# A change to a kernel

A Trainium2 kernel in Tile for eight cores. Each change is traced through the code before it is run; then its result is given, and at the end why.

## The inputs

From the reference program:

~~~python
kernel_name = 'mk_sandwich_d1_jaxref_r4_e3824c'
~~~

The reference program's inputs, by name, type and shape, before any split over the cores:

~~~text
L0_attn_x: bfloat16 [8, 1024, 512]
L0_attn_w_project: bfloat16 [1536, 512]
L0_attn_w_out: bfloat16 [512, 512]
L0_ffn_gate_w: bfloat16 [512, 64]
L0_ffn_bias: bfloat16 [64]
L0_ffn_w_gate: bfloat16 [64, 512, 192]
L0_ffn_w_up: bfloat16 [64, 512, 192]
L0_ffn_w_down: bfloat16 [64, 192, 512]
L0_ffn_ws_gate: bfloat16 [512, 192]
L0_ffn_ws_up: bfloat16 [512, 192]
L0_ffn_ws_down: bfloat16 [192, 512]
~~~

## The kernel

This version passes the check below. Parts that the changes do not touch are left out, as marked.

~~~python
import itertools
import ml_dtypes
import numpy as np
import concourse.bass as bass
from concourse import mybir
from concourse.kernels.custom_comms.mesh import (
    tile_mesh_allgather_device,
    tile_mesh_alltoall_device,
)
F32 = mybir.dt.float32
F16 = mybir.dt.float16
BF = mybir.dt.bfloat16
I32 = mybir.dt.int32
ALU = mybir.AluOpType
AF = mybir.ActivationFunctionType
AX = mybir.AxisListType
GROUPS = [list(range(8))]
CAP = 96
TAKE = (6, 6, 6, 4, 3, 2)
EPS = 1e-5
def input_shard_spec():
    cores = ("core_a", "core_b", "hbm")
    return {
        "L0_attn_x": (None, cores, None),
        "L0_ffn_w_gate": (cores, None, None),
        "L0_ffn_w_up": (cores, None, None),
        "L0_ffn_w_down": (cores, None, None),
    }
def _tables():
    i = np.arange(128)
    big = np.zeros((128, 4, 128), np.float32)
    big[:, 0] = np.eye(128)
    big[:, 1] = (i[:, None] <= i[None, :]).astype(np.float32)
    big[:, 2] = (i[:, None] < i[None, :]).astype(np.float32)
    big[:, 3, 0] = i
    big[:, 3, 64:128] = np.arange(64)[None, :] * CAP + 1
    pid = np.zeros((8, 16), np.float32)
    pid[:, 0:8] = np.eye(8)
    pid[:, 8:16] = (np.arange(8)[:, None] * 8 + np.arange(8)[None, :]) * 64
    iot = np.zeros((128, 144), np.float32)
    iot[:, 0:CAP] = np.arange(CAP)[None, :]
    iot[:, 96] = i * 128.0
    return big.reshape(128, 512), pid, np.eye(64, dtype=np.float16), iot.astype(np.float16)
def kernel(tc, ins, outs):
# ... lines 45 to 56 left out
    X2 = nc.dram_tensor("x2_rows", [8, 8, 128, 512], F16)
    CUM = nc.dram_tensor("cum_rows", [64, 64, 128], F16)
    YE = nc.dram_tensor("ye_rows", [8, 8, CAP, 512], BF)
    pid = nc.sync.partition_id()
    from contextlib import ExitStack
    with ExitStack() as es:
        pool = lambda **kw: es.enter_context(tc.tile_pool(**kw))
        cst = pool(name="cst", bufs=1)
        big = pool(name="big", bufs=3)
        ew = pool(name="ew", bufs=1)
        wk = pool(name="wk", bufs=2)
        sm = pool(name="sm", bufs=2)
        ptp = pool(name="ptp", bufs=3)
        gp = pool(name="gp", bufs=4)
        ps_s = pool(name="ps_s", bufs=2, space=bass.MemoryType.PSUM)
        ps_a = pool(name="ps_a", bufs=1, space=bass.MemoryType.PSUM)
        ps_m = pool(name="ps_m", bufs=2, space=bass.MemoryType.PSUM)
        def misc(shape, dt, name):
            return ps_m.tile(shape, dt, name=name, tag="misc")
        x_sb = cst.tile([128, 8, 512], BF, name="x_sb")
# ... lines 77 to 79 left out
                in_=x_in[2 * p : 2 * p + 2].rearrange("b t h -> t b h"),
            )
        t16 = cst.tile([128, 3, 128], F16, name="t16")
        nc.scalar.dma_start(out=t16[:], in_=d_b16[:, :].rearrange("p (a b) -> p a b", a=3))
        tbf = cst.tile([128, 128], BF, name="tbf")
        nc.scalar.dma_start(out=tbf[:], in_=d_bbf[:, :])
        wq_nat = cst.tile([64, 3, 512], BF, name="wq_nat")
        nc.scalar.dma_start(
            out=wq_nat[:],
            in_=w_project[:, :].rearrange("(t r) h -> r t h", t=3)[bass.ds(nc.scalar.partition_id() * 64, 64)],
        )
        wo_nat = cst.tile([128, 4, 512], BF, name="wo_nat", tag="wohsh")
        nc.scalar.dma_start(out=wo_nat[:], in_=w_out[:, :].rearrange("(a p) d -> p a d", p=128))
        t32 = cst.tile([128, 128], F32, name="t32")
        iot = cst.tile([128, 144], F16, name="iot")
        id16, tri_inc, tri_str = t16[:, 0, :], t16[:, 1, :], t16[:, 2, :]
        tri_lt = tri_str
        idbf = tbf[:, :]
        iota_p, e96 = t32[:, 0:1], t32[:, 64:128]
        pidt = cst.tile([128, 16], F32, name="pidt")
        esel = cst.tile([64, 8], F16, name="esel")
        bias_t = cst.tile([128, 64], BF, name="bias_t")
        gw = cst.tile([128, 4, 64], BF, name="gw")
        wsg = cst.tile([128, 4, 2, 192], BF, name="wsg")
        wsd = cst.tile([96, 2, 512], BF, name="wsd")
        def late_loads():
            nc.sync.dma_start(out=gw[:], in_=ins["L0_ffn_gate_w"][:, :].rearrange("(c p) e -> p c e", p=128))
            nc.sync.dma_start(out=bias_t[:], in_=ins["L0_ffn_bias"][:].partition_broadcast(128))
            nc.sync.dma_start(out=wsg[:, :, 0, :], in_=ins["L0_ffn_ws_gate"][:, :].rearrange("(c p) f -> p c f", p=128))
            nc.sync.dma_start(out=wsg[:, :, 1, :], in_=ins["L0_ffn_ws_up"][:, :].rearrange("(c p) f -> p c f", p=128))
            nc.sync.dma_start(out=t32[:], in_=d_big[:, 384:512])
            nc.sync.dma_start(out=iot[:], in_=d_iot[:, :])
            nc.sync.dma_start(out=pidt[:], in_=d_pid[bass.ds(pid, 1), :].partition_broadcast(128).rearrange("p a b -> p (a b)"))
            nc.sync.dma_start(out=esel[:], in_=d_eye[:, bass.ds(pid * 8, 8)])
            nc.sync.dma_start(out=wsd[:], in_=ins["L0_ffn_ws_down"][:, :].rearrange("(a p) d -> p a d", p=96))
        ones16 = cst.tile([128, 32], F16, name="ones16")
        nc.vector.memset(ones16[:], 1.0)
        zeros64 = cst.tile([64, 16], F32, name="zeros64")
        nc.vector.memset(zeros64[:], 0.0)
        mhalf = cst.tile([128, 2], F32, name="mhalf")
        nc.gpsimd.memset(mhalf[:], -0.5)
        rcs = cst.tile([128, 8, 16], F32, name="rcs")
        XT = [big.tile([128, 8, 1024], F16, name=f"xt{p}", tag="big") for p in range(4)]
        def rstd_of(mv, n, name, pool_pow=False):
            r = sm.tile([128, n, 1], F32, name=name)
# ... lines 125 to 128 left out
            v = sm.tile([128, n, 1], F32, name=name + "_v")
            t = sm.tile([128, n, 1], F32, name=name + "_t")
            nc.vector.tensor_scalar_add(out=v[:], in0=mv[:, :, 1:2], scalar1=EPS)
            ri = r[:].bitcast(I32)
            nc.vector.tensor_scalar(out=ri, in0=v[:].bitcast(I32), scalar1=1, scalar2=None, op0=ALU.logical_shift_right)
            nc.vector.tensor_scalar(out=ri, in0=ri, scalar1=-1.0, scalar2=float(0x5F1FFFF9), op0=ALU.mult, op1=ALU.add)
            for c2, c1_ in ((0.703952253, 0.703952253 * 2.38924456), (0.5, 1.5)):
# ... lines 136 to 139 left out
        def stats(srcs, name, pool_pow=False):
            n = len(srcs)
            st = sm.tile([128, n, 6], F32, name=name + "_st")
            mv = sm.tile([128, n, 2], F32, name=name + "_mv")
            for b in range(n):
                nc.vector.bn_stats(out=st[:, b, :], in_=srcs[b])
                nc.vector.bn_aggr(out=mv[:, b, :], in_=st[:, b, :])
            return mv, rstd_of(mv, n, name + "_rs", pool_pow)
        def ln1_stats(lo, hi):
            st = sm.tile([128, hi - lo, 6], F32, name=f"l1s{lo}", bufs=1)
            mv = sm.tile([128, hi - lo, 2], F32, name=f"l1m{lo}", bufs=1)
            for b in range(lo, hi):
                nc.vector.bn_stats(out=st[:, b - lo, :], in_=x_sb[:, b, :])
                nc.vector.bn_aggr(out=mv[:, b - lo, :], in_=st[:, b - lo, :])
            return mv, rstd_of(mv, hi - lo, f"l1r{lo}")
        def ln1(p, mv, rs, o):
            xn = wk.tile([128, 2, 512], F16, name="xn", tag="h16", bufs=2)
            tp = misc([128, 2, 4, 128], F16, "xtp")
            mine = wk.tile([128, 2, 512], F16, name="mine", bufs=2)
            for b in range(2):
                nc.vector.tensor_scalar(
                    out=xn[:, b, :], in0=x_sb[:, 2 * p + b, :], scalar1=mv[:, o + b, 0:1], scalar2=rs[:, o + b, :],
                    op0=ALU.subtract, op1=ALU.mult,
                )
                for c in range(4):
                    nc.tensor.transpose(tp[:, b, c, :], xn[:, b, c * 128 : (c + 1) * 128], id16)
            nc.scalar.copy(mine[:, 0], tp[:, 0].rearrange("p c t -> p (c t)"))
            nc.vector.tensor_copy(mine[:, 1], tp[:, 1].rearrange("p c t -> p (c t)"))
            tile_mesh_allgather_device(
                tc, XT[p][:], mine[:].rearrange("p b f -> p (b f)"), "R p f -> S p R f", replica_groups=GROUPS, stream="x"
            )
        wT = cst.tile([128, 4, 3, 64], BF, name="wT")
        woT = cst.tile([128, 8, 512], BF, name="woT")
        def prep_weights():
            tp = misc([128, 4, 3, 64], BF, "wtp")
            for c in range(4):
                for t in range(3):
                    nc.tensor.transpose(tp[:, c, t, :], wq_nat[:, t, c * 128 : (c + 1) * 128], idbf[0:64, 0:64])
            nc.scalar.copy(wT[:], tp[:])
        def prep_wout():
            for r2 in range(4):
                tp = misc([128, 2, 4, 128], BF, "wotp")
                for i in range(2):
                    r = 2 * r2 + i
                    for o in range(4):
                        for half in range(2):
                            nc.tensor.transpose(
                                tp[64 * half : 64 * half + 64, i, o, :],
                                wo_nat[:, o, r * 64 : (r + 1) * 64], idbf,
                            )
                nc.vector.tensor_copy(
                    woT[:, 2 * r2 : 2 * r2 + 2, :], tp[:].rearrange("p i o t -> p i (o t)")
                )
        def qkv(p, res):
            xv = XT[p][:].rearrange("p r (b c t) -> p r b c t", b=2, c=4)
            qk = [wk.tile([128, 1024], F16, name=f"qk{t}") for t in range(2)]
            v = wk.tile([128, 2, 8, 64], F16, name="v")
            res.extend(qk + [v])
            def proj(t, half):
                ps = misc([128, 512], F32, "qkps")
                for c in range(4):
                    for b in range(2):
                        nc.tensor.matmul(
                            ps[64 * b : 64 * b + 64, :], lhsT=wT[:, c, t, :],
                            rhs=xv[:, 4 * half : 4 * half + 4, b, c, :],
                            start=(c == 0), stop=(c == 3),
                        )
                nc.scalar.copy(qk[t][:, half * 512 : (half + 1) * 512], ps[:])
            proj(0, 0)
            yield
            proj(1, 0)
            yield
            for half in range(2):
                ps = misc([128, 2, 4, 64], F32, "vps")
                for b in range(2):
                    for r in range(4):
                        for c in range(4):
                            nc.tensor.matmul(
                                ps[:, b, r, :], lhsT=xv[:, 4 * half + r, b, c, :], rhs=wT[:, c, 2, :],
                                start=(c == 0), stop=(c == 3),
                            )
                nc.vector.tensor_copy(v[:, :, 4 * half : 4 * half + 4], ps[:])
                yield
            proj(0, 1)
            yield
            proj(1, 1)
            yield
        def attention(p, res, oXs):
            qT, kT, v = res
            oT = wk.tile([128, 1024], F16, name="oT", bufs=1)
            steps = [(qc, j) for qc in range(2) for j in range(4 * qc + 4)]
            acc = {}
            def scores(qc, j):
                q0 = max(128 * j, 512 * qc)
                w = 512 * (qc + 1) - q0
                pt = ptp.tile([128, 4, 512], F16, name="pt")
                for pr in range(2):
                    s_ps = ps_s.tile([128, 2, 512], F32, name="s_ps")
# ... lines 238 to 253 left out
            def values(qc, j, pt, c0, w):
                last = 4 * qc + 3
                if j == 0:
                    acc["o"] = ps_a.tile([128, 512], F32, name="o_ps")
                    acc["l"] = ps_a.tile([128, 512], F32, name="l_ps")
# ... lines 259 to 272 left out
                if j == last:
                    lt = wk.tile([128, 16, 32], F32, name="lt", tag="f32")
# ... lines 275 to 277 left out
                    rb = wk.tile([128, 16, 32], F32, name="rb", tag="f32")
                    nc.vector.tensor_copy(rb[:], rc.to_broadcast([128, 16, 32]))
                    rl = wk.tile([128, 512], F32, name="rl", tag="f32")
# ... lines 281 to 292 left out
            oX = wk.tile([128, 8, 128], F16, name="oX", bufs=1)
# ... lines 294 to 297 left out
        def attention_safe(p, res, oXs):
            qT, kT, v = res
            oT = wk.tile([128, 1024], F16, name="oT", bufs=1)
            scale = float(1.0 / np.sqrt(32.0))
            for qc in range(2):
                o_ps = ps_a.tile([128, 512], F32, name="o_ps")
                l_ps = ps_a.tile([128, 512], F32, name="l_ps")
                for bh in range(4):
                    hs = slice(32 * bh, 32 * bh + 32)
                    for qt in range(4):
                        q0 = 512 * qc + 128 * qt
                        n = q0 // 128 + 1
                        s_ps = ps_s.tile([128, 2, 512], F32, name="s_ps")
# ... lines 311 to 321 left out
                        nm = sm.tile([128, 1], F32, name="nm")
                        nc.vector.tensor_reduce(out=nm[:], in_=sv[:, 0 : 128 * n], axis=AX.X, op=ALU.max)
                        nc.vector.tensor_scalar(out=nm[:], in0=nm[:], scalar1=-scale, scalar2=None, op0=ALU.mult)
                        pn = ptp.tile([128, 4, 512], F16, name="pn", tag="pt")
# ... lines 326 to 346 left out
                rl = wk.tile([128, 512], F32, name="rl", tag="f32")
# ... lines 348 to 350 left out
            oX = wk.tile([128, 8, 128], F16, name="oX", bufs=1)
            tile_mesh_alltoall_device(
                tc, oX[:], oT[:].rearrange("p (s t) -> p s t", s=8), replica_groups=GROUPS, stream="o"
            )
            oXs.append(oX)
        t_sb = cst.tile([128, 8, 512], F32, name="t_sb")
        c1 = cst.tile([128, 8], F32, name="c1")
        inc = cst.tile([64, 64], F32, name="inc")
        exc = cst.tile([64, 64], F32, name="exc")
        slot_i = cst.tile([128, 8, 6], I32, name="slot_i")
        w_k = cst.tile([128, 8, 6], F32, name="w_k")
        kf = cst.tile([128, 8, 8], F32, name="kf")
        def post(p, oXs, xo, routed):
            oX = oXs[0]
            aps = [misc([128, 512], F32, "a_ps") for _ in range(2)]
            for r in range(8):
                for b in range(2):
                    nc.tensor.matmul(
                        aps[b][:], lhsT=oX[64 * b : 64 * b + 64, r, :], rhs=woT[64 * b : 64 * b + 64, r, :],
                        start=(r == 0), stop=(r == 7),
                    )
            mv, rs = stats([a[:] for a in aps], "l2", p < 2)
            nc.vector.tensor_tensor(
                out=c1[:, 2 * p : 2 * p + 2].unsqueeze(2), in0=mv[:, :, 0:1], in1=rs[:], op=ALU.mult
            )
            for b in range(2):
                nc.vector.scalar_tensor_tensor(
                    out=t_sb[:, 2 * p + b, :], in0=aps[b][:], scalar=rs[:, b, :], in1=x_sb[:, 2 * p + b, :],
                    op0=ALU.mult, op1=ALU.add,
                )
            yield from norm2(p, xo, routed)
        def norm2(p, xo, routed):
            mv2, rs2 = stats([t_sb[:, 2 * p + b, :] for b in range(2)], "l3", p < 2)
            xn2 = wk.tile([128, 2, 512], F16, name="xn2", tag="h16", bufs=2)
# ... lines 385 to 393 left out
            yield -4
            tp = misc([128, 4, 2, 128], F16, "x2tp")
            for b in range(2):
                for c in range(4):
                    nc.tensor.transpose(tp[:, c, b, :], xn2[:, b, c * 128 : (c + 1) * 128], id16)
            xn2T = wk.tile([128, 4, 2, 128], F16, name="xn2T", bufs=1)
            nc.vector.tensor_copy(xn2T[:], tp[:])
            xo.append(xn2T)
            yield -1
        def router(p, xo, ro):
            xn2T = xo[0]
            lg = misc([128, 2, 64], F32, "lg")
            for b in range(2):
                for c in range(4):
                    nc.tensor.matmul(lg[:, b, :], lhsT=xn2T[:, c, b, :], rhs=gw[:, c, :], start=(c == 0), stop=(c == 3))
            sc = sm.tile([128, 2, 64], F32, name="sc")
            nc.scalar.activation(out=sc[:], in_=lg[:], func=AF.Tanh, scale=0.5)
            nc.vector.tensor_scalar(out=sc[:], in0=sc[:], scalar1=0.5, scalar2=0.5, op0=ALU.mult, op1=ALU.add)
            sb = sm.tile([128, 2, 64], F32, name="sb")
            nc.vector.tensor_tensor(out=sb[:], in0=sc[:], in1=bias_t[:].unsqueeze(1).to_broadcast([128, 2, 64]), op=ALU.add)
            g4 = sb[:].rearrange("p b (g i) -> p (b g) i", i=8)
            hi1 = sm.tile([128, 16, 4], F32, name="hi1")
            lo1 = sm.tile([128, 16, 4], F32, name="lo1")
            V = nc.vector.tensor_tensor
            V(out=hi1[:], in0=g4[:, :, 0:4], in1=g4[:, :, 4:8], op=ALU.max)
            V(out=lo1[:], in0=g4[:, :, 0:4], in1=g4[:, :, 4:8], op=ALU.min)
            n = 4
            hi, lo = hi1, lo1
            while n > 1:
                n //= 2
                h2 = sm.tile([128, 16, n], F32, name=f"hi_{n}")
                l2 = sm.tile([128, 16, n], F32, name=f"lo_{n}")
                m2 = sm.tile([128, 16, n], F32, name=f"mi_{n}")
                V(out=h2[:], in0=hi[:, :, 0:n], in1=hi[:, :, n : 2 * n], op=ALU.max)
                V(out=m2[:], in0=hi[:, :, 0:n], in1=hi[:, :, n : 2 * n], op=ALU.min)
                V(out=l2[:], in0=lo[:, :, 0:n], in1=lo[:, :, n : 2 * n], op=ALU.max)
                V(out=l2[:], in0=l2[:], in1=m2[:], op=ALU.max)
                hi, lo = h2, l2
            gs = sm.tile([128, 2, 8], F32, name="gs")
            V(out=gs[:].rearrange("p b g -> p (b g)").unsqueeze(2), in0=hi[:], in1=lo[:], op=ALU.add)
            cmp = sm.tile([128, 2, 8, 8], F32, name="cmp")
            V(
# ... lines 436 to 438 left out
            pen = sm.tile([128, 2, 8], F32, name="pen")
            nc.vector.tensor_reduce(out=pen[:].unsqueeze(3), in_=cmp[:], axis=AX.X, op=ALU.add)
            nc.vector.tensor_scalar(out=pen[:], in0=pen[:], scalar1=3.5, scalar2=-1e30, op0=ALU.is_gt, op1=ALU.mult)
            tmp = sm.tile([128, 2, 64], F32, name="tmp")
            V(
                out=tmp[:].rearrange("p b (g i) -> p (b g) i", i=8), in0=g4,
                in1=pen[:].rearrange("p b g -> p (b g)").unsqueeze(2).to_broadcast([128, 16, 8]), op=ALU.add,
            )
            top = sm.tile([128, 2, 8], F32, name="top")
            for b in range(2):
                nc.vector.max(out=top[:, b, :], in_=tmp[:, b, :])
            sel = sm.tile([128, 2, 64], F16, name="sel")
            V(out=sel[:], in0=tmp[:], in1=top[:, :, 5:6].to_broadcast([128, 2, 64]), op=ALU.is_ge)
            yield -3
            cps = misc([64, 2, 128], F32, "cps")
            for b in range(2):
                nc.tensor.matmul(cps[:, b, :], lhsT=sel[:, b, :], rhs=tri_inc, start=True, stop=True)
            cum = sm.tile([64, 2, 128], F16, name="cum")
            nc.vector.tensor_copy(cum[:], cps[:])
            cumX = sm.tile([64, 8, 256], F16, name="cumX", bufs=1)
            tile_mesh_allgather_device(
                tc, cumX[:], cum[:].rearrange("p b t -> p (b t)"), "R p f -> S p R f", replica_groups=GROUPS, stream="c"
            )
            ro.append((sc, sel, tmp, top, cumX))
            yield -3
        def totals(p, ro):
            cumX = ro[0][4]
            V = nc.vector.tensor_tensor
            cv = cumX[:].rearrange("p r (b t) -> p b r t", b=2)
            for b in range(2):
                nc.sync.dma_start(out=CUM[:, 16 * p + 8 * b : 16 * p + 8 * b + 8, :], in_=cv[:, b])
            tot = sm.tile([64, 16], F32, name="tot")
            nc.vector.tensor_copy(tot[:].rearrange("p (b r) -> p b r", b=2), cv[:, :, :, 127])
            sl = slice(16 * p, 16 * p + 16)
            nc.vector.tensor_tensor_scan(
                out=inc[:, sl], data0=tot[:], data1=zeros64[:],
                initial=(0.0 if p == 0 else inc[:, 16 * p - 1 : 16 * p]), op0=ALU.add, op1=ALU.add,
            )
            V(out=exc[:, sl], in0=inc[:, sl], in1=tot[:], op=ALU.subtract)
            yield
        def slots(p, ro):
            sc, sel, tmp, top, _ = ro[0]
            V = nc.vector.tensor_tensor
            sl = slice(16 * p, 16 * p + 16)
            wv = sm.tile([128, 2, 64], F32, name="wv")
            V(out=wv[:], in0=sc[:], in1=sel[:], op=ALU.mult)
            ws = sm.tile([128, 2, 1], F32, name="ws")
            nc.vector.tensor_reduce(out=ws[:], in_=wv[:], axis=AX.X, op=ALU.add)
            nc.vector.reciprocal(ws[:], ws[:])
            for b in range(2):
                nc.vector.tensor_scalar(out=wv[:, b], in0=wv[:, b], scalar1=ws[:, b], scalar2=2.5, op0=ALU.mult, op1=ALU.mult)
            yield
            ob = sm.tile([64, 2, 8], F32, name="ob")
            V(
                out=ob[:], in0=exc[:, sl].rearrange("p (b r) -> p b r", b=2),
                in1=pidt[0:64, 0:8].unsqueeze(1).to_broadcast([64, 2, 8]), op=ALU.mult,
            )
            obr = sm.tile([64, 2, 1], F32, name="obr")
            nc.vector.tensor_reduce(out=obr[:], in_=ob[:], axis=AX.X, op=ALU.add)
            ob16 = sm.tile([64, 2], F16, name="ob16")
            nc.vector.tensor_scalar_min(out=ob16[:].unsqueeze(2), in0=obr[:], scalar1=1024.0)
            obb = sm.tile([64, 2, 128], F16, name="obb")
            nc.vector.tensor_copy(obb[:], ob16[:].unsqueeze(2).to_broadcast([64, 2, 128]))
            pps = misc([128, 2, 64], F32, "pps")
            for b in range(2):
                nc.tensor.matmul(pps[:, b, :], lhsT=tri_str, rhs=sel[:, b, :], start=True, stop=False)
                nc.tensor.matmul(pps[:, b, :], lhsT=obb[:, b, :], rhs=id16[0:64, 0:64], start=False, stop=True)
            vld = sm.tile([128, 2, 64], F32, name="vld")
            nc.vector.tensor_scalar(out=vld[:], in0=pps[:], scalar1=float(CAP) - 0.5, scalar2=None, op0=ALU.is_lt)
            V(out=wv[:], in0=wv[:], in1=vld[:], op=ALU.mult)
            key = sm.tile([128, 2, 64], F32, name="key")
            V(out=key[:], in0=pps[:], in1=e96.unsqueeze(1).to_broadcast([128, 2, 64]), op=ALU.add)
            V(out=vld[:], in0=vld[:], in1=sel[:], op=ALU.mult)
            V(out=key[:], in0=key[:], in1=vld[:], op=ALU.mult)
            for b in range(2):
                nc.vector.max(out=kf[:, 2 * p + b, :], in_=key[:, b, :])
            kp = kf[:, 2 * p : 2 * p + 2, 0:6]
            nc.vector.tensor_scalar(
                out=slot_i[:, 2 * p : 2 * p + 2, :], in0=kp, scalar1=1.0, scalar2=0.0, op0=ALU.subtract, op1=ALU.max
            )
            yield
            eq = sm.tile([128, 2, 6, 64], F32, name="eq", bufs=1)
            V(
                out=eq[:], in0=key[:].unsqueeze(2).to_broadcast([128, 2, 6, 64]),
                in1=kp.unsqueeze(3).to_broadcast([128, 2, 6, 64]), op=ALU.is_equal,
            )
            yield
            V(out=eq[:], in0=eq[:], in1=wv[:].unsqueeze(2).to_broadcast([128, 2, 6, 64]), op=ALU.mult)
            nc.vector.tensor_reduce(out=w_k[:, 2 * p : 2 * p + 2, :].unsqueeze(3), in_=eq[:], axis=AX.X, op=ALU.add)
            yield
        def glu(dst, g_ap, u_ap, shape, tag):
            th = wk.tile(shape, F32, name="th" + tag, bufs=1)
            nc.scalar.activation(out=th[:], in_=g_ap, func=AF.Tanh, scale=0.5)
            h1 = th
            nc.vector.scalar_tensor_tensor(out=h1[:], in0=th[:], scalar=1.0, in1=g_ap, op0=ALU.add, op1=ALU.mult)
            nc.vector.scalar_tensor_tensor(out=dst, in0=h1[:], scalar=0.5, in1=u_ap, op0=ALU.mult, op1=ALU.mult)
        def shared_h(p, xo):
            xn2T = xo[0]
            for ft in range(2):
                ps = misc([96, 2, 256], F32, "shp")
                for gu in range(2):
                    for c in range(4):
                        nc.tensor.matmul(
                            ps[:, gu, :], lhsT=wsg[:, c, gu, 96 * ft : 96 * ft + 96],
                            rhs=xn2T[:, c].rearrange("p b t -> p (b t)"), start=(c == 0), stop=(c == 3),
                        )
                glu(hsh[:, p, ft].rearrange("p b t -> p (b t)"), ps[:, 0], ps[:, 1], [96, 256], "s")
                yield
        xgT = cst.tile([128, 8, 4, CAP], F16, name="xgT")
        def dispatch(nt):
            S = CAP
            cumt = cst.tile([64, 8, 128], F16, name="cumt")
            nc.sync.dma_start(out=cumt[0:nt], in_=CUM[bass.ds(pid * 8, 8), 0:nt, :].rearrange("e i t -> i e t"))
            i16 = sm.tile([64, 2, nt], F16, name="i16")
            nc.vector.tensor_scalar_min(out=i16[:, 0, :], in0=exc[:, 0:nt], scalar1=1024.0)
            nc.vector.tensor_scalar_min(out=i16[:, 1, :], in0=inc[:, 0:nt], scalar1=1024.0)
            bps = misc([nt, 2, 8], F32, "bps")
            for a in range(2):
                nc.tensor.matmul(bps[:, a, :], lhsT=i16[:, a, :], rhs=esel[:], start=True, stop=True)
            ei = sm.tile([nt, 2, 8], F16, name="ei")
            nc.vector.tensor_copy(ei[:], bps[:])
            te = sm.tile([nt, 8, 2], F16, name="te")
            nc.vector.tensor_copy(te[:, :, 0], iot[0:nt, 96:97].to_broadcast([nt, 8]))
            nc.vector.tensor_copy(te[:, :, 1], bps[:, 0, :])
            oh = cst.tile([64, 8, S], F16, name="oh")
            oh2 = cst.tile([64, 8, S], F16, name="oh2")
            io = iot[0:nt, 0:S].unsqueeze(1).to_broadcast([nt, 8, S])
            nc.vector.tensor_tensor(
                out=oh[0:nt], in0=io, in1=ei[:, 0, :].unsqueeze(2).to_broadcast([nt, 8, S]), op=ALU.is_ge
            )
            nc.vector.tensor_tensor(
                out=oh2[0:nt], in0=io, in1=ei[:, 1, :].unsqueeze(2).to_broadcast([nt, 8, S]), op=ALU.is_ge
            )
            nc.vector.tensor_tensor(out=oh[0:nt], in0=oh[0:nt], in1=oh2[0:nt], op=ALU.subtract)
            yield -2
            tps = misc([S, 8, 2], F32, "tps")
            for j in range(8):
                nc.tensor.matmul(tps[:, j, :], lhsT=oh[0:nt, j, :], rhs=te[:, j, :], start=True, stop=True)
            need = sm.tile([S, 8], F32, name="need")
            nc.vector.tensor_scalar(
                out=need[:].unsqueeze(2), in0=tps[:, :, 1:2], scalar1=-1.0, scalar2=iota_p[0:S], op0=ALU.mult, op1=ALU.add
            )
            tb = sm.tile([S, 8], F32, name="tb")
            nc.vector.tensor_copy(tb[:].unsqueeze(2), tps[:, :, 0:1])
            cnt = sm.tile([S, 8], F32, name="cnt")
            for h in range(2):
                cp = misc([S, 4, 128], F32, "cp")
                for i in range(4):
                    j = 4 * h + i
                    nc.tensor.matmul(cp[:, i, :], lhsT=oh[0:nt, j, :], rhs=cumt[0:nt, j, :], start=True, stop=True)
                for i in range(4):
                    j = 4 * h + i
                    jk = sm.tile([S, 128], F16, name="jk")
                    nc.vector.tensor_scalar(
                        out=jk[:], in0=cp[:, i, :], scalar1=need[:, j : j + 1], scalar2=0.0, op0=ALU.is_le, op1=ALU.add,
                        accum_out=cnt[:, j : j + 1],
                    )
            nc.vector.tensor_tensor(out=cnt[:], in0=cnt[:], in1=tb[:], op=ALU.add)
            tok = sm.tile([S, 8], I32, name="tok")
            nc.vector.tensor_scalar_min(out=tok[:], in0=cnt[:], scalar1=float(nt * 128 - 1))
            xg = cst.tile([S, 8, 512], F16, name="xg", tag="xgye")
            xflat = X2[:, :, :, :].rearrange("b r t h -> (b r t) h")
            for j in range(8):
                nc.gpsimd.indirect_dma_start(
                    out=xg[:, j, :], out_offset=None, in_=xflat,
                    in_offset=bass.IndirectOffsetOnAxis(ap=tok[:, j : j + 1], axis=0),
                )
            yield -3
            for j2 in range(4):
                tp = misc([128, 2, 4, 128], F16, "xgtp")
                for i in range(2):
                    for c in range(4):
                        nc.tensor.transpose(
                            tp[:, i, c, 0:S], xg[:, 2 * j2 + i, c * 128 : (c + 1) * 128], id16[0:S, 0:S]
                        )
                nc.vector.tensor_copy(xgT[:, 2 * j2 : 2 * j2 + 2], tp[:, :, :, 0:S])
                yield -1
        wts = []
        def load_weights(part):
            if part == 0:
                wd = big.tile([96, 8, 2, 512], BF, name="wd", tag="big")
                wga = big.tile([128, 5, 2, 4, 192], BF, name="wga", tag="big")
                wgb = ew.tile([128, 3, 2, 4, 192], BF, name="wgb")
                wts.extend([wd, wga, wgb])
            wd, wga, wgb = wts
            for j in range(8):
                wgu = wga[:, j] if j < 5 else wgb[:, j - 5]
                nc.sync.dma_start(out=wgu[:, 0], in_=ins["L0_ffn_w_gate"][j].rearrange("(c p) f -> p c f", p=128))
                nc.sync.dma_start(out=wgu[:, 1], in_=ins["L0_ffn_w_up"][j].rearrange("(c p) f -> p c f", p=128))
                nc.sync.dma_start(out=wd[:, j], in_=ins["L0_ffn_w_down"][j].rearrange("(a p) d -> p a d", p=96))
        def experts():
            ye = cst.tile([CAP, 8, 512], BF, name="ye", tag="xgye")
            wd, wga, wgb = wts
            hs = {}
            def up(j):
                wgu = wga[:, j] if j < 5 else wgb[:, j - 5]
                ps = misc([96, 2, 2, CAP], F32, "eps")
                for gu in range(2):
                    for ft in range(2):
                        for c in range(4):
                            nc.tensor.matmul(
                                ps[:, gu, ft, :], lhsT=wgu[:, gu, c, 96 * ft : 96 * ft + 96], rhs=xgT[:, j, c, :],
                                start=(c == 0), stop=(c == 3),
                            )
                hs[j] = wk.tile([96, 2, CAP], BF, name="he")
                glu(hs[j][:], ps[:, 0], ps[:, 1], [96, 2, CAP], "e")
            def down(j):
                dp = misc([CAP, 512], F32, "dps")
                for ft in range(2):
                    nc.tensor.matmul(dp[:], lhsT=hs[j][:, ft, :], rhs=wd[:, j, ft, :], start=(ft == 0), stop=(ft == 1))
                nc.scalar.copy(ye[:, j, :], dp[:])
                if j % 2 == 1:
                    tile_mesh_allgather_device(
                        tc, YE[:, j - 1 : j + 1, :, :], ye[:, j - 1 : j + 1, :], "R p j f -> S R j p f",
                        replica_groups=GROUPS, stream="y",
                    )
            up(0)
            yield
            for j in range(8):
                if j < 7:
                    up(j + 1)
                    yield
                down(j)
                yield
        def gathers(ti, n):
            yflat = YE[:, :, :, :].rearrange("r j s h -> (r j s) h")
            g = big.tile([128, 2, 6, 512], BF, name="g", tag="big") if ti % 2 == 0 else gtiles[0]
            gtiles[:] = [g]
            for k in range(n):
                nc.gpsimd.indirect_dma_start(
                    out=g[:, ti % 2, k, :], out_offset=None, in_=yflat,
                    in_offset=bass.IndirectOffsetOnAxis(ap=slot_i[:, ti, k : k + 1], axis=0),
                )
            return g
        gtiles = []
        def final(ti, n, g=None):
            p, b = divmod(ti, 2)
            fin = wk.tile([128, 512], BF, name="fin", bufs=3)
            yp = misc([128, 512], F32, "yp")
            for ft in range(2):
                nc.tensor.matmul(
                    yp[:], lhsT=hsh[:, p, ft, b, :], rhs=wsd[:, ft, :], start=(ft == 0), stop=(ft == 1 and n == 0),
                )
            for k in range(n):
                dk = gp.tile([128, 128], F16, name="dk")
                nc.vector.tensor_scalar_mul(out=dk[:], in0=id16, scalar1=w_k[:, ti, k : k + 1])
                nc.tensor.matmul(yp[:], lhsT=dk[:], rhs=g[:, b, k, :], start=False, stop=(k == n - 1))
            mv, rs = stats([yp[:]], "l4")
            cc = sm.tile([128, 1], F32, name="cc")
            nc.vector.scalar_tensor_tensor(
                out=cc[:], in0=mv[:, 0, 0:1], scalar=rs[:, 0, :], in1=c1[:, ti : ti + 1], op0=ALU.mult, op1=ALU.add
            )
            u = wk.tile([128, 512], F32, name="u", tag="f32")
            nc.vector.scalar_tensor_tensor(
                out=u[:], in0=yp[:], scalar=rs[:, 0, :], in1=t_sb[:, ti, :], op0=ALU.mult, op1=ALU.add
            )
            nc.vector.tensor_scalar(out=fin[:], in0=u[:], scalar1=cc[:], scalar2=None, op0=ALU.subtract)
            yield
            outX = cst.tile([128, 8, 512], BF, name="outX", tag="xgye")
            tile_mesh_allgather_device(
                tc, outX[:], fin[:], "R p f -> S p R f", replica_groups=GROUPS, stream="f"
            )
            nc.sync.dma_start(out=out[ti].rearrange("(r t) h -> t r h", t=128), in_=outX[:])
            yield
        def guard(bad):
            mm = sm.tile([128, 2], F32, name="mm", bufs=1)
            rv = rcs[:].rearrange("p a b -> p (a b)")
            nc.vector.tensor_reduce(out=mm[:, 0:1], in_=rv, axis=AX.X, op=ALU.min)
            nc.vector.tensor_reduce(out=mm[:, 1:2], in_=rv, axis=AX.X, op=ALU.max)
            nc.vector.tensor_scalar(out=mm[:, 0:1], in0=mm[:, 0:1], scalar1=1.0 / 30000.0, scalar2=None, op0=ALU.is_ge)
            ok = sm.tile([128, 2], F16, name="ok", bufs=1)
            nc.vector.scalar_tensor_tensor(
                out=ok[:, 0:1], in0=mm[:, 1:2], scalar=1000.0, in1=mm[:, 0:1], op0=ALU.is_le, op1=ALU.mult
            )
            kk = sm.tile([128, 4], F32, name="kk", bufs=1)
            nc.vector.tensor_scalar(out=kk[:, 0:1], in0=kf[:, 3, 4:5], scalar1=0.5, scalar2=None, op0=ALU.is_le)
            for i, (b, k) in enumerate(((4, 3), (5, 2))):
                nc.vector.scalar_tensor_tensor(
                    out=kk[:, i + 1 : i + 2], in0=kf[:, b, k : k + 1], scalar=0.5, in1=kk[:, i : i + 1],
                    op0=ALU.is_le, op1=ALU.mult,
                )
            nc.vector.tensor_copy(ok[:, 1:2], kk[:, 2:3])
            nc.vector.scalar_tensor_tensor(
                out=ok[0:64, 1:2], in0=inc[:, 47:48], scalar=CAP - 0.5, in1=kk[0:64, 2:3], op0=ALU.is_ge, op1=ALU.mult
            )
            fp = misc([1, 2, 16], F32, "fps")
            nc.tensor.matmul(fp[:, 0, :], lhsT=ok[:, 0:1], rhs=ones16[:, 0:16], start=True, stop=True)
            nc.tensor.matmul(fp[:, 1, :], lhsT=ok[:, 1:2], rhs=ones16[:, 0:16], start=True, stop=True)
            fs = sm.tile([1, 2, 16], F32, name="fs", bufs=1)
            nc.vector.tensor_copy(fs[:], fp[:])
            fX = sm.tile([1, 8, 32], F32, name="fX", bufs=1)
            tile_mesh_allgather_device(
                tc, fX[:], fs[:].rearrange("p a b -> p (a b)"), "R p f -> S p R f", replica_groups=GROUPS, stream="g"
            )
            yield -4
            lo = sm.tile([1, 2], F32, name="lo", bufs=1)
            nc.vector.tensor_reduce(
                out=lo[:].unsqueeze(2), in_=fX[:].rearrange("p r (a b) -> p a r b", a=2)[:, :, :, 0], axis=AX.X, op=ALU.min
            )
            nc.vector.tensor_scalar(out=lo[:], in0=lo[:], scalar1=127.5, scalar2=None, op0=ALU.is_lt)
            nc.vector.scalar_tensor_tensor(
                out=bad[:], in0=lo[:, 0:1], scalar=2.0, in1=lo[:, 1:2], op0=ALU.mult, op1=ALU.add
            )
            yield
        def whole_again():
# ... lines 744 to 746 left out
            for p in range(4):
                XT[p] = big.tile([128, 8, 1024], F16, name=f"xt{p}", tag="big")
                if p == 0:
                    ln1(0, *m0, 0)
                else:
                    ln1(p, *m1, 2 * p - 2)
                r_, o_, x_, q_ = [], [], [], []
                run(qkv(p, r_), attention_safe(p, r_, o_), post(p, o_, x_, True), router(p, x_, q_), totals(p, q_))
                run(slots(p, q_), shared_h(p, x_))
            experts_again()
        def experts_again():
            wts.clear()
            load_weights(0)
            run(dispatch(64), experts())
            for ti in range(8):
                run(final(ti, 6, gathers(ti, 6)))
        def route_rest():
            x_, q_ = [], []
            run(norm2(3, x_, True), router(3, x_, q_), totals(3, q_), slots(3, q_))
            experts_again()
        step = [0]
        lanes = []
        def pri(gen, off):
            while True:
                with tc.high_priority(off):
                    r = next(gen, "end")
                if r == "end":
                    return
                yield r
        def until(n):
            yield n
        def lane(rate, *gens):
            lanes.append([rate, 0.0, 0, itertools.chain(*gens)])
        def advance(lane_):
            r = next(lane_[3], "end")
            if r == "end":
                lanes.remove(lane_)
                return False
            if r is not None:
                lane_[2] = step[0] - r if r < 0 else r
            return True
        def weave(main):
            for _ in main:
                for la in list(lanes):
                    la[1] = min(la[1] + la[0], max(la[0], 1.0) + 1.0)
                    while la[1] >= 1.0 and la[2] <= step[0]:
                        la[1] -= 1.0
                        if not advance(la):
                            break
                step[0] += 1
        def drain():
            while lanes:
                for la in list(lanes):
                    advance(la)
        def run(*gens):
            for _ in itertools.chain(*gens):
                pass
        res = [[] for _ in range(4)]
        oXs = [[] for _ in range(4)]
        xo = [[] for _ in range(4)]
        ro = [[] for _ in range(4)]
        gs = {}
        bad = sm.tile([1, 1], I32, name="bad", bufs=1)
        def gather_all():
            for ti, n in enumerate(TAKE):
                gs[ti] = gathers(ti, n)
                yield
        def finals():
            for ti, n in enumerate(TAKE):
                yield from final(ti, n, gs[ti])
        engines = {mybir.EngineType.Pool, mybir.EngineType.SP, mybir.EngineType.PE}
        HP = 400
        with tc.manual_schedule(engines=engines):
# ... lines 820 to 829 left out
            hsh = cst.tile([96, 4, 2, 2, 128], BF, name="hsh", tag="wohsh")
            lane(1, qkv(1, res[1]))
            weave(attention(0, res[0], oXs[0]))
            lane(2, until(12 + 2), pri(post(0, oXs[0], xo[0], True), HP), pri(router(0, xo[0], ro[0]), HP), shared_h(0, xo[0]), pri(totals(0, ro[0]), HP))
            lane(0.7, qkv(2, res[2]))
            weave(attention(1, res[1], oXs[1]))
            load_weights(0)
            lane(
                2, until(24 + 2), pri(post(1, oXs[1], xo[1], True), HP), pri(router(1, xo[1], ro[1]), HP),
                shared_h(1, xo[1]), pri(totals(1, ro[1]), HP), slots(0, ro[0]),
            )
            lane(0.7, qkv(3, res[3]))
            weave(attention(2, res[2], oXs[2]))
            lane(
                2, until(36 + 2), pri(post(2, oXs[2], xo[2], True), HP), pri(router(2, xo[2], ro[2]), HP),
                slots(1, ro[1]), pri(totals(2, ro[2]), HP), pri(dispatch(48), HP), shared_h(2, xo[2]), slots(2, ro[2]),
                pri(experts(), HP),
            )
            weave(attention(3, res[3], oXs[3]))
            drain()
            lane(1, pri(gather_all(), HP))
            lane(1, post(3, oXs[3], xo[3], False), shared_h(3, xo[3]), final(6, 0), final(7, 0))
            lane(1, guard(bad))
            drain()
            lane(1, finals())
            drain()
        rv = nc.values_load(bad[0:1, 0:1], min_val=0, max_val=3)
        with tc.If(rv >= 2):
            whole_again()
        with tc.If(rv == 1):
            route_rest()
~~~

## The check

Each version is built for the chip and then run in the instruction-level simulator with its race detector on. The run must end, and the outputs must be finite and agree with the reference within bounds. A version can fail by a data race, a semaphore race, a deadlock, NaN or inf, wrong values, a read of memory that it has not written, or a refusal by the build. The simulator fills memory that was never written with NaN and refuses most reads of bytes that still belong to an earlier tile. Tile gives a tile its slot at its first write; tiles of one tag take their slots in the order in which the code first writes them, while other ready work may be reordered; a deadlock over slots is found when the kernel is built. The race detector takes semaphore waits and drains, with what follows from them, as order. Queue order serves between TensorE's matmuls and transposes, except in the row-tile case below; on another engine it does not order a compute instruction's write after an earlier compute instruction's read, whatever the distance. It also counts as data races, when nothing orders them, two engines on one PSUM bank and 32-partition quadrant, reads included; two matmuls from different row tiles of one tiling mode into one bank and quadrant; and two Pool instructions in which different Q7 cores both read or both write the same 16 partitions, the cores being counted from each operand's start partition. A wait on an engine's compute instruction covers its earlier compute instructions. Most reads of SBUF or PSUM bytes last written under another tensor's name are refused, padding included.

## Change 1, to the kernel above

~~~diff
--- before.py
+++ after.py
@@ -16,7 +16,7 @@
 AX = mybir.AxisListType
 GROUPS = [list(range(8))]
 CAP = 96
-TAKE = (6, 6, 6, 4, 3, 2)
+TAKE = (6, 6, 6, 3, 3, 2)
 EPS = 1e-5
 def input_shard_spec():
     cores = ("core_a", "core_b", "hbm")
@@ -83,7 +83,7 @@
         nc.scalar.dma_start(out=t16[:], in_=d_b16[:, :].rearrange("p (a b) -> p a b", a=3))
         tbf = cst.tile([128, 128], BF, name="tbf")
         nc.scalar.dma_start(out=tbf[:], in_=d_bbf[:, :])
-        wq_nat = cst.tile([64, 3, 512], BF, name="wq_nat")
+        wq_nat = cst.tile([64, 3, 512], BF, name="wq_nat", tag="wq_oh")
         nc.scalar.dma_start(
             out=wq_nat[:],
             in_=w_project[:, :].rearrange("(t r) h -> r t h", t=3)[bass.ds(nc.scalar.partition_id() * 64, 64)],
@@ -155,7 +155,7 @@
         def ln1(p, mv, rs, o):
             xn = wk.tile([128, 2, 512], F16, name="xn", tag="h16", bufs=2)
             tp = misc([128, 2, 4, 128], F16, "xtp")
-            mine = wk.tile([128, 2, 512], F16, name="mine", bufs=2)
+            mine = wk.tile([128, 2, 512], F16, name="mine", tag="fin", bufs=4)
             for b in range(2):
                 nc.vector.tensor_scalar(
                     out=xn[:, b, :], in0=x_sb[:, 2 * p + b, :], scalar1=mv[:, o + b, 0:1], scalar2=rs[:, o + b, :],
@@ -406,7 +406,7 @@
             for b in range(2):
                 for c in range(4):
                     nc.tensor.matmul(lg[:, b, :], lhsT=xn2T[:, c, b, :], rhs=gw[:, c, :], start=(c == 0), stop=(c == 3))
-            sc = sm.tile([128, 2, 64], F32, name="sc")
+            sc = sm.tile([128, 2, 64], F32, name="sc", bufs=3)
             nc.scalar.activation(out=sc[:], in_=lg[:], func=AF.Tanh, scale=0.5)
             nc.vector.tensor_scalar(out=sc[:], in0=sc[:], scalar1=0.5, scalar2=0.5, op0=ALU.mult, op1=ALU.add)
             sb = sm.tile([128, 2, 64], F32, name="sb")
@@ -447,7 +447,7 @@
             top = sm.tile([128, 2, 8], F32, name="top")
             for b in range(2):
                 nc.vector.max(out=top[:, b, :], in_=tmp[:, b, :])
-            sel = sm.tile([128, 2, 64], F16, name="sel")
+            sel = sm.tile([128, 2, 64], F16, name="sel", bufs=3)
             V(out=sel[:], in0=tmp[:], in1=top[:, :, 5:6].to_broadcast([128, 2, 64]), op=ALU.is_ge)
             yield -3
             cps = misc([64, 2, 128], F32, "cps")
@@ -560,7 +560,7 @@
             te = sm.tile([nt, 8, 2], F16, name="te")
             nc.vector.tensor_copy(te[:, :, 0], iot[0:nt, 96:97].to_broadcast([nt, 8]))
             nc.vector.tensor_copy(te[:, :, 1], bps[:, 0, :])
-            oh = cst.tile([64, 8, S], F16, name="oh")
+            oh = cst.tile([64, 8, S], F16, name="oh", tag="wq_oh")
             oh2 = cst.tile([64, 8, S], F16, name="oh2")
             io = iot[0:nt, 0:S].unsqueeze(1).to_broadcast([nt, 8, S])
             nc.vector.tensor_tensor(
@@ -596,23 +596,16 @@
             nc.vector.tensor_tensor(out=cnt[:], in0=cnt[:], in1=tb[:], op=ALU.add)
             tok = sm.tile([S, 8], I32, name="tok")
             nc.vector.tensor_scalar_min(out=tok[:], in0=cnt[:], scalar1=float(nt * 128 - 1))
-            xg = cst.tile([S, 8, 512], F16, name="xg", tag="xgye")
+            xg = cst.tile([S, 8, 512], F16, name="xg")
             xflat = X2[:, :, :, :].rearrange("b r t h -> (b r t) h")
             for j in range(8):
                 nc.gpsimd.indirect_dma_start(
                     out=xg[:, j, :], out_offset=None, in_=xflat,
                     in_offset=bass.IndirectOffsetOnAxis(ap=tok[:, j : j + 1], axis=0),
                 )
-            yield -3
-            for j2 in range(4):
-                tp = misc([128, 2, 4, 128], F16, "xgtp")
-                for i in range(2):
-                    for c in range(4):
-                        nc.tensor.transpose(
-                            tp[:, i, c, 0:S], xg[:, 2 * j2 + i, c * 128 : (c + 1) * 128], id16[0:S, 0:S]
-                        )
-                nc.vector.tensor_copy(xgT[:, 2 * j2 : 2 * j2 + 2], tp[:, :, :, 0:S])
-                yield -1
+            xgs[:] = [xg]
+            yield
+        xgs = []
         wts = []
         def load_weights(part):
             if part == 0:
@@ -627,9 +620,21 @@
                 nc.sync.dma_start(out=wgu[:, 1], in_=ins["L0_ffn_w_up"][j].rearrange("(c p) f -> p c f", p=128))
                 nc.sync.dma_start(out=wd[:, j], in_=ins["L0_ffn_w_down"][j].rearrange("(a p) d -> p a d", p=96))
         def experts():
-            ye = cst.tile([CAP, 8, 512], BF, name="ye", tag="xgye")
+            ye = cst.tile([CAP, 8, 512], BF, name="ye")
+            xg = xgs[0]
             wd, wga, wgb = wts
             hs = {}
+            def turn(j2):
+                tp = ps_s.tile([128, 2, 4, 128], F16, name="xgtp", tag="s_ps")
+                for i in range(2):
+                    for c in range(4):
+                        nc.tensor.transpose(
+                            tp[:, i, c, 0:CAP], xg[:, 2 * j2 + i, c * 128 : (c + 1) * 128], id16[0:CAP, 0:CAP]
+                        )
+                if j2 % 2:
+                    nc.vector.tensor_copy(xgT[:, 2 * j2 : 2 * j2 + 2], tp[:, :, :, 0:CAP])
+                else:
+                    nc.scalar.copy(xgT[:, 2 * j2 : 2 * j2 + 2], tp[:, :, :, 0:CAP])
             def up(j):
                 wgu = wga[:, j] if j < 5 else wgb[:, j - 5]
                 ps = misc([96, 2, 2, CAP], F32, "eps")
@@ -643,18 +648,22 @@
                 hs[j] = wk.tile([96, 2, CAP], BF, name="he")
                 glu(hs[j][:], ps[:, 0], ps[:, 1], [96, 2, CAP], "e")
             def down(j):
-                dp = misc([CAP, 512], F32, "dps")
+                dp = ps_a.tile([CAP, 512], F32, name="dps", tag=("o_ps", "l_ps")[j % 2])
                 for ft in range(2):
                     nc.tensor.matmul(dp[:], lhsT=hs[j][:, ft, :], rhs=wd[:, j, ft, :], start=(ft == 0), stop=(ft == 1))
                 nc.scalar.copy(ye[:, j, :], dp[:])
-                if j % 2 == 1:
+                lo = {1: 0, 3: 2, 5: 4, 6: 6, 7: 7}.get(j)
+                if lo is not None:
                     tile_mesh_allgather_device(
-                        tc, YE[:, j - 1 : j + 1, :, :], ye[:, j - 1 : j + 1, :], "R p j f -> S R j p f",
+                        tc, YE[:, lo : j + 1, :, :], ye[:, lo : j + 1, :], "R p j f -> S R j p f",
                         replica_groups=GROUPS, stream="y",
                     )
+            turn(0)
             up(0)
             yield
             for j in range(8):
+                if j % 2 == 0 and j < 6:
+                    turn(j // 2 + 1)
                 if j < 7:
                     up(j + 1)
                     yield
@@ -671,9 +680,10 @@
                 )
             return g
         gtiles = []
+        outs_n = [0]
         def final(ti, n, g=None):
             p, b = divmod(ti, 2)
-            fin = wk.tile([128, 512], BF, name="fin", bufs=3)
+            fin = wk.tile([128, 512], BF, name="fin", tag="fin", bufs=4)
             yp = misc([128, 512], F32, "yp")
             for ft in range(2):
                 nc.tensor.matmul(
@@ -694,7 +704,11 @@
             )
             nc.vector.tensor_scalar(out=fin[:], in0=u[:], scalar1=cc[:], scalar2=None, op0=ALU.subtract)
             yield
-            outX = cst.tile([128, 8, 512], BF, name="outX", tag="xgye")
+            outX = (
+                cst.tile([128, 8, 512], BF, name="outXa", tag="xg") if outs_n[0] % 2 == 0
+                else ew.tile([128, 8, 512], BF, name="outXb", tag="wgb")
+            )
+            outs_n[0] += 1
             tile_mesh_allgather_device(
                 tc, outX[:], fin[:], "R p f -> S p R f", replica_groups=GROUPS, stream="f"
             )
@@ -711,7 +725,7 @@
                 out=ok[:, 0:1], in0=mm[:, 1:2], scalar=1000.0, in1=mm[:, 0:1], op0=ALU.is_le, op1=ALU.mult
             )
             kk = sm.tile([128, 4], F32, name="kk", bufs=1)
-            nc.vector.tensor_scalar(out=kk[:, 0:1], in0=kf[:, 3, 4:5], scalar1=0.5, scalar2=None, op0=ALU.is_le)
+            nc.vector.tensor_scalar(out=kk[:, 0:1], in0=kf[:, 3, 3:4], scalar1=0.5, scalar2=None, op0=ALU.is_le)
             for i, (b, k) in enumerate(((4, 3), (5, 2))):
                 nc.vector.scalar_tensor_tensor(
                     out=kk[:, i + 1 : i + 2], in0=kf[:, b, k : k + 1], scalar=0.5, in1=kk[:, i : i + 1],
@@ -836,22 +850,21 @@
             load_weights(0)
             lane(
                 2, until(24 + 2), pri(post(1, oXs[1], xo[1], True), HP), pri(router(1, xo[1], ro[1]), HP),
-                shared_h(1, xo[1]), pri(totals(1, ro[1]), HP), slots(0, ro[0]),
+                shared_h(1, xo[1]), pri(totals(1, ro[1]), HP),
             )
             lane(0.7, qkv(3, res[3]))
             weave(attention(2, res[2], oXs[2]))
             lane(
                 2, until(36 + 2), pri(post(2, oXs[2], xo[2], True), HP), pri(router(2, xo[2], ro[2]), HP),
-                slots(1, ro[1]), pri(totals(2, ro[2]), HP), pri(dispatch(48), HP), shared_h(2, xo[2]), slots(2, ro[2]),
-                pri(experts(), HP),
+                shared_h(2, xo[2]), pri(totals(2, ro[2]), HP), pri(dispatch(48), HP),
             )
             weave(attention(3, res[3], oXs[3]))
             drain()
-            lane(1, pri(gather_all(), HP))
-            lane(1, post(3, oXs[3], xo[3], False), shared_h(3, xo[3]), final(6, 0), final(7, 0))
-            lane(1, guard(bad))
+            lane(1, slots(0, ro[0]), slots(1, ro[1]), slots(2, ro[2]))
+            lane(1, pri(experts(), HP), pri(gather_all(), HP))
+            lane(1, post(3, oXs[3], xo[3], False), shared_h(3, xo[3]), guard(bad))
             drain()
-            lane(1, finals())
+            lane(1, final(6, 0), final(7, 0), finals())
             drain()
         rv = nc.values_load(bad[0:1, 0:1], min_val=0, max_val=3)
         with tc.If(rv >= 2):
~~~

### Trace

1. The hunks, in order.
 - TAKE[3] goes 4→3.
 - `wq_nat` takes cst tag `wq_oh`.
 - `mine` takes wk tag `fin`, bufs 4.
 - `sc` and `sel` go to bufs 3.
 - `oh` shares `wq_oh`.
 - `xg` leaves `xgye`; `dispatch` loses its transposes and stores `xgs`.
 - `ye` gets its own tag, and `turn` transposes into PSUM tag `s_ps`.
 - `dps` moves to tags `o_ps`/`l_ps`; the `YE` allgather goes out in five pieces.
 - `fin` bufs 4; `outX` alternates between tags `xg` and `wgb`.
 - `guard` reads `kf[:, 3, 3:4]`.
 - The lanes are rearranged: `slots` leaves the woven lanes and joins a drained one beside experts, post(3) and guard.

2. TAKE and the guard column. With three gathers for tile 3, ranks 0 to 2 are used, so the first unused rank is 3. `kf[:, 3, 3:4]` tests exactly that rank. The index pairs agree.

3. Tag `wq_oh`: `wq_nat` is 3·512·2 = 3072 B, `oh` is 8·96·2 = 1536 B. `wq_nat` has its printed readers in `prep_weights`, and `oh` is first written in `dispatch(48)`. Could `oh` land on live weights? The product is held in `wT`, so the later code has no need of `wq_nat`; the release orders the two.

4. Tag `fin`: four slots of max(2048, 1024) = 2048 B. Four `mine` tiles come first, then `fin` tiles that wait on the release of each `mine`. No cycle appears, because each `mine` ends with its allgather.

5. `sc` and `sel`: routers 0, 1, 2 write three tiles each before any `slots` runs. With three slots none is recycled. `tmp` and `top` are unpacked in `slots` but never read there, so their two slots suffice. `cumX` (bufs 1) is last read by `totals(p)`, which comes before `router(p+1)` writes it. Closed.

6. PSUM. `xgtp` is 2·4·128·2 = 2048 B, one bank, inside an `s_ps` slot of 4096 B. Pools: 2·2 + 2 + 2 = 8 banks. The transpose writes F16 runs of 96 elements starting on multiples of 256 B. The Trainium skill's PSUM page says a 2-byte transpose places each element properly when runs are even and start on 4 bytes, so this holds. ScalarE and VectorE may read F16 from PSUM.

7. Does `up` ever outrun `turn`? `turn(0)` fills experts 0 and 1 before `up(0)`. At j=0 `turn(1)` fills 2 and 3; j=1 runs `up(2)`. At j=4 `turn(3)` fills 6 and 7, before `up(5)`; j=5 runs `up(6)`. Every read has its writer.

8. Allgather pieces: j=1 gives 0:2, j=3 gives 2:4, j=5 gives 4:6, j=6 gives 6:7, j=7 gives 7:8. All eight rows are covered once. `outXa` is 8·512·2 = 8192 B, as is `xg`; `outXb` is 8192 B in a 9216 B `wgb` slot. Both earlier tiles have finished their printed uses by `final`.

9. Space. Net growth: +8192 for a separate `ye`, +1024 for `fin`, +512 for `sc`, +256 for `sel`, −1536 for `oh`: 8448 B. The printed tiles add up as follows: cst about 77120, big 3·16384 = 49152, ew 9216, wk about 37376, ptp 12288, gp 1024, sm about 25200. That is about 211400 B against about 208 KiB. The margin is near 1.4 KB; tiles in left-out lines of `attention_safe`, `values` and `rstd_of` could use it, so the exact total cannot be formed. It stays an open risk, not a finding.

10. The last lanes. After the first `drain()` the list is empty, and three lanes are added: L1 = slots(0), slots(1), slots(2); L2 = experts, gather_all; L3 = post(3), shared_h(3), guard. `drain` calls `advance` once per lane per round and ignores `la[2]`, so `yield -4` delays nothing there.

11. L1 by round. `slots` has four yields: after `wv`, after `slot_i`, after the first `eq`, after `w_k`. `kf[:, 2*p + b, :]` is written in the second segment. So slots(0) takes rounds 1 to 4 and writes kf 0 and 1 in round 2. In round 5 the chain enters slots(1), first segment only. Round 6 writes kf 2 and 3. Round 10 writes kf 4 and 5. Round 12 is the last segment.

12. L2: experts has 1 + 7·2 + 1 = 16 yields, so gather_all starts in round 17. `slot_i` is complete after round 10, so the gathers find their indices. Closed.

13. L3: `post` has no yield before `yield from norm2`. Round 1 runs to `yield -4`, round 2 to `yield -1`, round 3 runs shared_h ft=0, round 4 ft=1. In round 5 the chain enters `guard` and runs it to its own `yield -4`. Lines 385 to 393 of `norm2` are left out; on the printed yields the guard starts in round 5. To be harmless it would have to start in round 10 or later, five hidden yields more.

14. What does `guard` read in that segment? `in0=kf[:, 3, 4:5]` is now `in0=kf[:, 3, 3:4]`, followed by `kf[:, 4, 3:4]` and `kf[:, 5, 2:3]`. At that point only kf 0 and 1 have been written, in round 2. Could the scheduler repair this? Dependencies follow the traced order: the read is traced before the write, so the later `nc.vector.max` becomes a write after a read and is held behind the guard. The printed code has no memset of `kf`, and `kf` has its own cst slot with no earlier owner. Before the change all three `slots` were drained before the guard's lane was made, so this read was covered.

15. What follows? `inc[:, 47:48]` comes from totals(2), drained earlier, so it is sound. The kf bytes are the simulator's NaN fill. The comparison `is_le` with 0.5 would turn NaN into 0, set `bad` to 1 and send the run into `route_rest`, which recomputes the outputs. The values could therefore come out finite and right; the fault is the read itself, which the check names as a failure.

16. Weighing. The guard's read of `kf[:, 3]`, `kf[:, 4]` and `kf[:, 5]` four to five rounds ahead of its writer follows from the printed yields on every schedule. The space total is only a possible refusal. The forecast is a read of memory never written; a report as NaN on the way is the nearest alternative, and a silent fallback through `route_rest` the smaller one.

Verdict before the run: it reads memory that it has not written, or goes out of bounds (chance of passing: 12 in 100).

### Result

The version read memory that it had not written, or went out of bounds.

~~~text
concourse.bass_interp.WorkerFailure: Worker process crashed during simulation: 1 (exit code 1), 2 (exit code 1), 3 (exit code 1), 4 (exit code 1), 5 (exit code 1), 6 (exit code 1), 7 (exit code 1), 8 (exit code 1)
Worker 1 raised RuntimeError: Attempt to read data for sbuf tensor kf_168 (id: 35) accessed memory that's uninitialized
(The other workers' errors are in this exception's `raised`, and on stderr.)
~~~

## Trying a fix

Steps 13 and 14 found this fault. The `kf_168` that Worker 1 reports is the `kf` tile, whose tiles 3 to 5 `guard` reads in round 5 before `slots` writes them. `guard` must follow `slots(2)` in the same lane; that order needs no count of yields.

~~~diff
--- before.py
+++ after.py
@@ -861,7 +861,7 @@
             weave(attention(3, res[3], oXs[3]))
             drain()
-            lane(1, slots(0, ro[0]), slots(1, ro[1]), slots(2, ro[2]))
+            lane(1, slots(0, ro[0]), slots(1, ro[1]), slots(2, ro[2]), guard(bad))
             lane(1, pri(experts(), HP), pri(gather_all(), HP))
-            lane(1, post(3, oXs[3], xo[3], False), shared_h(3, xo[3]), guard(bad))
+            lane(1, post(3, oXs[3], xo[3], False), shared_h(3, xo[3]))
             drain()
             lane(1, final(6, 0), final(7, 0), finals())
~~~

The three `slots` take rounds 1 to 12, so `guard` starts in round 13, after kf 3, 4 and 5 are written in rounds 6 and 10. No tile is added, so the space total stands. The fault may have hidden another in the five `YE` pieces, the gathers or the `outX` slots, and the shifted `fps` matmuls alter the TensorE order. These weigh less than the cured fault. Chance of passing: 80 in 100.

The patched version passed the check.

The pass confirms that `guard` behind `slots(2, ro[2])` cures the uninitialized read, with simulated outputs in bounds; the patched version was not run on a chip. The forecast's feared second fault did not show. The patch gives up tracing `guard` beside the last `slots`: it enters in round 13, though kf is complete in round 10. A lane for `guard(bad)` made after the `drain()` that empties these lanes would also keep the order.

## Why change 1 failed

The check gives the rule: bytes must be written before they are read. Tile takes dependencies in traced order, so a later `max` cannot feed an earlier read. Before the change a `drain()` had emptied every `slots` before the guard's lane existed.

By the code a chip would be harmed too: leftover bytes would enter the low bit of `bad`, so `route_rest` could be skipped when ranks beyond `TAKE` exist, or run needlessly.

The trace in hindsight. The forecast of the failure was right. Steps 11, 13 and 14 decided it and hold on the printed yields.

Step 16 is false in "four to five rounds ahead of its writer". `kf[:, 3]` is written in round 6, one round after the guard; `kf[:, 4]` and `kf[:, 5]` in round 10, five rounds after.

Step 13 rests on left-out lines of `norm2`, and says so; the failure fits its count. Step 4's order of `mine` tiles rests on unprinted calls. Step 15 on NaN through `is_le` is a guess that no run shows.

The result settles step 9's doubt: the build accepted the space, since the simulator ran. The patched version keeps every other part of the change and passed, so the check found no second fault in them.

To carry over. When generators are moved between round-robin lanes, count the yields up to each read of a shared tile and to each write of the exact columns read, or put the reader behind the writer in one lane, since Tile orders them only as traced. A drain that used to separate writer from reader may have gone with the move.
